# A change to a kernel

A Trainium2 kernel in raw Bass. Each change is traced through the code before it is run; then its result is given, and at the end why.

## The inputs

From the reference program:

~~~python
kernel_name = 'mk_seq_preln_d1_jaxref_r4_89ed1e'
_drawn_inputs = setup_inputs
def setup_inputs(seed: int=0):
    np.random.seed(seed)
    _w = jnp.asarray
    def _L0_attn_setup():
        import jax, jax.numpy as jnp
        import numpy as np
        ALPHA = 1.2
        A = 1.0
        BANDWIDTH = 1.0
        D_INTRINSIC = 2
        SPHERE_RADIUS = 1.0
        NUM_HEADS = 16
        HIDDEN = 256
        HEAD_DIM = HIDDEN // NUM_HEADS
        EPS = 1e-07
        def _l2norm(t):
            n = jnp.sqrt(jnp.sum(t * t, axis=-1, keepdims=True))
            return t / jnp.maximum(n, 1e-12)
        key = jax.random.key(seed)
        k1, k2, k3, k4, k5 = jax.random.split(key, 5)
        B, S = (2, 512)
        scale = 0.02
        return {'x': jax.random.normal(k1, (B, S, HIDDEN), dtype=jnp.float32), 'w_qkv': jax.random.normal(k2, (3 * HIDDEN, HIDDEN), dtype=jnp.float32) * scale, 'b_qkv': jnp.zeros((3 * HIDDEN,), dtype=jnp.float32), 'w_out': jax.random.normal(k3, (HIDDEN, HIDDEN), dtype=jnp.float32) * scale, 'b_out': jnp.zeros((HIDDEN,), dtype=jnp.float32)}
    _L0_attn_in = _L0_attn_setup()
    def _L0_ffn_setup():
        import jax, jax.numpy as jnp
        import numpy as np
        TOP_K = 2
        key = jax.random.key(seed)
        ks = jax.random.split(key, 8)
        B, S, D = (2, 512, 256)
        N_r, N_s = (16, 2)
        u = jax.random.normal(ks[0], (B, S, D), dtype=jnp.float32)
        centroids = jax.random.normal(ks[1], (N_r, D), dtype=jnp.float32)
        expert_biases = jnp.zeros((N_r,), dtype=jnp.float32)
        Wr = jax.random.normal(ks[2], (N_r, D, D), dtype=jnp.float32) * (1.0 / np.sqrt(D))
        br = jax.random.normal(ks[3], (N_r, D), dtype=jnp.float32) * 0.01
        Ws = jax.random.normal(ks[4], (N_s, D, D), dtype=jnp.float32) * (1.0 / np.sqrt(D))
        bs = jax.random.normal(ks[5], (N_s, D), dtype=jnp.float32) * 0.01
        return {'u': u, 'centroids': centroids, 'expert_biases': expert_biases, 'Wr': Wr, 'br': br, 'Ws': Ws, 'bs': bs}
    _L0_ffn_in = _L0_ffn_setup()
    _d = {'L0_attn_x': _L0_attn_in['x'], 'L0_attn_w_qkv': _L0_attn_in['w_qkv'], 'L0_attn_b_qkv': _L0_attn_in['b_qkv'], 'L0_attn_w_out': _L0_attn_in['w_out'], 'L0_attn_b_out': _L0_attn_in['b_out'], 'L0_ffn_centroids': _L0_ffn_in['centroids'], 'L0_ffn_expert_biases': _L0_ffn_in['expert_biases'], 'L0_ffn_Wr': _L0_ffn_in['Wr'], 'L0_ffn_br': _L0_ffn_in['br'], 'L0_ffn_Ws': _L0_ffn_in['Ws'], 'L0_ffn_bs': _L0_ffn_in['bs']}
    _x0 = _d['L0_attn_x']
    _d['L0_attn_x'] = jax.random.normal(jax.random.fold_in(jax.random.key(seed), 1), (2, 2048, 256), dtype=_x0.dtype)
    del _x0
    return _d
def setup_inputs(seed=0):
    import zlib
    import numpy as np
    out = dict(_drawn_inputs(seed))
    spreads = {'L0_attn_b_qkv': (0.0, 0.1),
     'L0_attn_b_out': (0.0, 0.1),
     'L0_ffn_expert_biases': (0.0, 0.8)}
    factors = {'L0_attn_w_qkv': 8.0, 'L0_ffn_br': 8.0, 'L0_ffn_bs': 8.0}
    for name, (base, spread) in spreads.items():
        noise = np.random.default_rng([zlib.crc32(name.encode()), seed]).standard_normal(out[name].shape)
        drawn = base * np.exp(spread * noise) if base else spread * noise
        out[name] = jnp.asarray(drawn.astype(out[name].dtype))
    for name, factor in factors.items():
        out[name] = (out[name] * factor).astype(out[name].dtype)
    return out
~~~

## The kernel

This version passes the check below. Parts that the changes do not touch are left out, as marked.

~~~python
import concourse.bass as bass
from concourse import mybir
from contextlib import ExitStack
def pre_ln_arccos_attention_moe_kernel(nc, x, w_qkv, b_qkv, w_out, b_out, centroids, expert_biases,
                                       Wr, br, Ws, bs, out):
    fp32 = mybir.dt.float32
    bf16 = mybir.dt.bfloat16
    ALU = mybir.AluOpType
    ACT = mybir.ActivationFunctionType
    AX = mybir.AxisListType
    B, S, D = x.shape
    P = 128
    HD = 16
    H = D // HD
    NH = B * H
    KT = S // P
    BT = KT // 2
    NB = 2 * NH
    KC = D // P
    NR = Wr.shape[0]
    NS = Ws.shape[0]
    G = 4
    NG = B * S // (G * P)
    GPB = NG // B
    GT = G * P
    PI = 3.141592653589793
    CLIP = 1.0 - 1e-7
    POWER = -2.0 - 1.2
# ... lines 29 to 32 left out
    qk_parts = nc.dram_tensor("qk_parts", (2, 3, NH, HD, S), bf16, kind="Internal").ap()
    head_out = nc.dram_tensor("head_out", (NH, 4, 32, 512), fp32, kind="Internal").ap()
    row_scale = nc.dram_tensor("row_scale", (NH, 4, 512), fp32, kind="Internal").ap()
    NE = NR + 1
    NC = (NE + 1) // 2
    NX = NR + NS
    expert_w = nc.dram_tensor("expert_w", (NC, P, KC, 2 * D), fp32, kind="Internal").ap()
    ctx = ExitStack()
    with ctx:
        def sb(name, shape, dt):
            return ctx.enter_context(nc.sbuf_tensor(name, shape, dt))
        def pb(name, shape, dt):
            return ctx.enter_context(nc.psum_tensor(name, shape, dt))
        def sem(name):
# ... lines 47 to 55 stand in the diff
        cen_t = sb("cen_t", [P, KC, NR], fp32)
        NBIAS = 4 * D + NR
        bias3 = sb("bias3", [3, NBIAS], bf16)
        ones3 = sb("ones3", [3, P], bf16)
        be_rows = sb("be_rows", [NX, D], fp32)
        order = sb("order", [P, NR], fp32)
        rows2 = sb("rows2", [P, 2, D], fp32)
        u2_t = sb("u2_t", [P, 2, KC, P], fp32)
        gate2 = sb("gate2", [P, 2, NX], fp32)
        gate2_t = sb("gate2_t", [NX, 2, P], fp32)
        small2 = sb("small2", [P, 256], fp32)
        ident = sb("ident", [P, P], fp32)
        identb = sb("identb", [P, P], bf16)
        consts = sb("consts", [P, 4], fp32)
        one_c, theta_c, eps_c = consts[:, 0:1], consts[:, 1:2], consts[:, 2:3]
# ... lines 71 to 87 left out
        psum = pb("psum", [P, 8, 512], fp32)
        banks = [psum[:, i, :] for i in range(8)]
# ... lines 90 to 144 left out
        stack_in = sem("stack_in")
        dve_step = sem("dve_step")
        un_step = sem("un_step")
        def wait(engine, semaphore, value):
            if not isinstance(value, int) or value > 0:
                engine.wait_ge(semaphore, value)
        held = sem("held")
        def hold(engine, semaphore, value):
            engine.wait_ge(semaphore, value)
            engine.sem_inc(held, 1)
# ... lines 155 to 176 left out
        def load_stacks(sp, k, h):
            head, buf = 2 * k + h, h % 2
            row = 0
            for part, times in ((0, 3), (1, 3), (2, 2)):
                for _ in range(times):
                    sp.dma_start(stacks[row:row + HD, 0, buf, :],
                                 qk_parts[0, part, bass.ds(head, 1), :, :].rearrange("o d s -> (o d) s")
                                 ).then_inc(stack_in, 16)
                    row += HD
            for row, n in ((0, 3), (3, 3), (6, 2)):
                sp.dma_start(stacks[row * HD:(row + n) * HD, 1, buf, :],
                             qk_parts[1, 0:n, bass.ds(head, 1), :, :].rearrange("p o d s -> (p o) d s")
                             ).then_inc(stack_in, 16)
        with nc.Block() as block:
            @block.gpsimd
            def _(pool):
# ... lines 193 to 197 left out
                nc.gpsimd.memset(ident[:, :], 0.0).then_inc(made, 1)
                nc.gpsimd.memset(identb[:, :], 0.0).then_inc(made, 1)
                nc.gpsimd.memset(ones3[:, :], 1.0).then_inc(made, 1)
                nc.gpsimd.memset(one_c, 1.0).then_inc(made, 1)
                nc.gpsimd.memset(theta_c, 1.0 + PI / 2).then_inc(made, 1)
                nc.gpsimd.memset(eps_c, LN_EPS).then_inc(made, 1)
                nc.gpsimd.memset(vp[:, :, :], 0.0).then_inc(made, 1)
# ... lines 205 to 307 left out
            def _(dve):
# ... lines 309 to 316 left out
                def centre(k, m):
                    g = 2 * k + m
                    dve.wait_ge(sd_ok, g + 1)
                    nc.vector.reciprocal(rstd, sd).then_inc(dve_step, 1)
                    dve.wait_ge(dve_step, g * (G + 1) + G + 1)
                    wait(dve, xt_ps, (g - 1) * KC)
                    for j in range(G):
                        nc.vector.tensor_scalar(xn[m % 2][:, j, :], xin[m % 2][:, j, :], mv[:, j, 0:1],
                                                rstd[:, j:j + 1], ALU.subtract, ALU.mult).then_inc(x_used, 1)
                def sums(k, j):
                    t = 2 * G * k + j
                    dve.wait_ge(sq_ok, t + 1)
                    wait(dve, norm_ok, t - 1)
                    nc.vector.reduce_sum(ssum[j % 2], sq[j % 2].rearrange("p (h d) -> p h d", d=HD),
                                         AX.X).then_inc(ss_ok, 1)
                def unit(k, j):
# ... lines 333 to 336 left out
                    nc.vector.reciprocal(rnorm[j % 2], norm[j % 2]).then_inc(un_step, 1)
                    dve.wait_ge(un_step, t * 2 + 2)
                    wait(dve, hi_ok, t - 1)
                    nc.vector.tensor_tensor(qn[j % 2].rearrange("p (h d) -> p h d", d=HD),
                                            ps_qk[j % 2].rearrange("p (h d) -> p h d", d=HD),
                                            rnorm[j % 2].unsqueeze(2).broadcast_to([P, 2 * H, HD]),
                                            ALU.mult).then_inc(qn_ok, 1)
                def remainder(k, j):
                    t = 2 * G * k + j
                    dve.wait_ge(hi_ok, t + 1)
                    wait(dve, low_ok, t - 1)
# ... lines 348 to 353 left out
                def evacuate(k, j):
                    dve.wait_ge(pt1_ps, 2 * G * k + j + 1)
                    if j % G == 0:
                        wait(dve, parts_out[j // G % 2], (k + j // (2 * G)) * 192 + 1)
# ... lines 358 to 387 left out
            def _(pe):
                pe.wait_ge(made, 11 + NR)
                pe.wait_ge(w_in, 16)
                for i in range(8):
# ... lines 392 to 395 left out
                    for kc in range(KC):
                        if i < 6:
                            last = nc.tensor.transpose(banks[i % 2][:, kc * P:(kc + 1) * P],
                                                       w_nat[:, i, kc * P:(kc + 1) * P], ident[:, :])
                        elif i == 6:
                            for oc in range(KC):
                                last = nc.tensor.transpose(banks[0][:, (kc * KC + oc) * P:(kc * KC + oc + 1) * P],
                                                           wo_nat[:, oc, kc * P:(kc + 1) * P], ident[:, :])
                        else:
                            last = nc.tensor.transpose(banks[1][:, kc * NR:(kc + 1) * NR],
                                                       cen_nat[:, kc * P:(kc + 1) * P], ident[0:NR, 0:NR])
                    last.then_inc(w_ps, 1)
# ... lines 408 to 410 left out
                def rows_t(k, m):
                    g = 2 * k + m
                    pe.wait_ge(x_used, g * G + G)
                    wait(pe, xt_ok, g * KC)
                    for c in range(KC):
                        for j in range(G):
                            last = nc.tensor.transpose(ps_xt[c][:, j * P:(j + 1) * P],
                                                       xn[m % 2][:, j, c * P:(c + 1) * P], ident[:, :])
                        last.then_inc(xt_ps, 1)
                def project(k, j):
# ... lines 421 to 423 left out
                    wait(pe, qn_ok, t - 1)
                    wait(pe, v_ok, t - 1)
                    q = j % G * P
                    for dst, a, b in ((ps_qk[j % 2], 0, 2 * D), (ps_v[j % 2], 2 * D, 3 * D)):
# ... lines 428 to 430 left out
                        mm = nc.tensor.matmul(dst, ones3[:, :], bias3[:, a:b], start=False, stop=True)
                    mm.then_inc(qk_ps, 1)
                def parts_rows(k, j):
                    t = 2 * G * k + j
                    pe.wait_ge(low_ok, t + 1)
                    for half, (ok, ps) in enumerate(((pt0_ok, pt0_ps), (pt1_ok, pt1_ps))):
                        wait(pe, ok, t)
                        for b in range(8 * half, 8 + 4 * half):
                            mm = nc.tensor.transpose(ps_pt[half][:, (b - 8 * half) * P:(b - 8 * half + 1) * P],
                                                     parts[j % 4][:, b // 4, b % 4 * P:(b % 4 + 1) * P],
                                                     identb[:, :])
                        mm.then_inc(ps, 1)
                def slot(k, j):
                    on(parts_rows, k, j - 4)
                    on(project, k, j)
                    if j % G == 2 and real(k, j + G - 2):
                        rows_t(k, j // G + 1)
                rows_t(0, 0)
# ... lines 449 to 463 stand in the diff
        nc_ok = sem("nc_ok")
        vp_ok = sem("vp_ok")
        sum_ps = sem("sum_ps")
        sum_ok = sem("sum_ok")
        head_stored = sem("head_stored")
        LOADS = 11 * 16
        LAST = NB // 4 - 1
        SIDE = (LAST + 1) // 2
        assert B == 2 and LAST + 1 - SIDE == KT // 2
        room = V[:, 0:H, :, :].rearrange("p a b c -> p (a b c)")
        at[0] = 0
        we_t = [carve([KC, D if c == NC - 1 else 2 * D]) for c in range(NC)]
        assert at[0] <= BT * S
# ... lines 477 to 482 left out
        ps_misc = banks[7]
        e_nat = rows2
        e_other = u2_t[:, :, :, :].rearrange("p h c n -> p (h c n)").rearrange("p (k n) -> p k n", k=KC)
        e_t = e_other
# ... lines 487 to 490 left out
                n *= d
            v = small2[:, cut[0]:cut[0] + n]
            cut[0] += n
            return v.rearrange("p (a d) -> p a d", a=2) if dims else v
        s_stat, s_mean = small(6), small(2)
# ... lines 496 to 502 stand in the diff
        et_ok = sem("et_ok")
        et_out = sem("et_out")
        side_sums = sem("side_sums")
        side_scl_ok = sem("side_scl_ok")
        side_scl_out = sem("side_scl_out")
# ... lines 508 to 520 left out
        side_g_ps = sem("side_g_ps")
        side_gt = sem("side_gt")
        side_w = [sem(f"side_w{i}") for i in range(3)]
        side_e_ps = sem("side_e_ps")
        side_e_ok = sem("side_e_ok")
# ... lines 526 to 533 stand in the diff
            for m in range(4):
                emit(0, m, "weights" if m == 3 else "")
            with engine.Fori(1, WEIGHTS) as k:
                for m in range(4):
                    emit(k, m, "weights")
            with engine.Fori(WEIGHTS, SIDE) as k:
                for m in range(4):
                    emit(k, m, "")
            for m in range(4):
                emit(SIDE, m, "tail")
            with engine.Fori(SIDE + 1, LAST) as k:
                for m in range(4):
                    emit(k, m, "tail")
            for m in range(4):
                emit(LAST, m, "tail")
        def expert(k, m):
            return 0 if isinstance(k, int) and k == 0 else 4 * (k - 1) + m + 1
        def has(k, m):
            return not (isinstance(k, int) and 4 * k + m >= NB)
        with nc.Block() as block:
            @block.sync
            def _(sp):
# ... lines 556 to 560 left out
                def side_rows(k):
# ... lines 562 to 566 left out
                    for c in range(KC):
                        sp.dma_start(side_raw[:, c, :], head_out[c * 8:(c + 1) * 8, bass.ds(t2 // 2, 1), 0:HD, q].rearrange(
                            "h o r s -> (h o) r s")).then_inc(side_in, 16)
                        sp.dma_start(side_scale[:, c, :],
                                     row_scale[c * 8:(c + 1) * 8, bass.ds(t2 // 2, 1), q].broadcast_to(
                                         [8, HD, 2 * P])).then_inc(side_in, 16)
                    sp.dma_start(rows2[:, :, :], x_rows[bass.ds(t2 * 2 * P, 2 * P), :].rearrange(
                        "(j p) d -> p j d", p=P)).then_inc(side_in, 16)
                def side_before(k, m):
                    if m == 0 and isinstance(k, int) and k == SIDE:
                        sp.wait_ge(head_stored, H * 16)
                        sp.wait_ge(et_out, NE * 16)
                        for dst, r in ((side_den, HD), (side_nrow, HD + 1)):
                            sp.dma_start(dst, head_out[0:H, :, r, :].rearrange("h j s -> (h j) s")
                                         ).then_inc(side_sums, 16)
                        sp.wait_ge(side_scl_ok, 1)
                        sp.dma_start(row_scale[0:H, :, :].rearrange("h j s -> (h j) s"), side_scl
                                     ).then_inc(side_scl_out, 16)
                        sp.wait_ge(side_scl_out, 16)
                        for c in range(3):
# ... lines 587 to 599 stand in the diff
                        hold(sp, side_e_ok, (k - SIDE + 1) * 2 * NE)
                        sp.dma_start(out_rows[bass.ds((k - SIDE) * 2 * P, 2 * P), :].rearrange(
                            "(j p) d -> p j d", p=P), rows2[:, :, :]).then_inc(side_out, 16)
                def emit(k, m, beside):
                    n = 4 * k + m
                    if beside == "tail":
                        side_before(k, m)
                    if beside == "weights":
                        if isinstance(k, int) and k == 0:
                            for e, dst in enumerate((e_nat[:, :, :], e_other)):
                                sp.dma_start(dst, Ws[e].rearrange("(c p) d -> p c d", p=P)).then_inc(en_in, 16)
                        else:
                            sp.dma_start(e_nat[:, :, :], Wr[bass.ds(4 * (k - 1) + m, 1), :, :].rearrange(
                                "o (c p) d -> p (o c) d", p=P)).then_inc(en_in, 16)
                    if isinstance(k, int) and n == NB - 1:
                        sp.wait_ge(sum_ps, (NB - 1) * BT)
                        for c in range(NC):
# ... lines 617 to 623 stand in the diff
                        hold(sp, sum_ok, head + 1)
                        sp.dma_start(head_out[bass.ds(head, 1)].rearrange("o j r s -> (o j r) s"),
                                     evac[:, :]).then_inc(head_stored, 16)
                    if beside == "weights":
                        hold(sp, et_ok, expert(k, m) + 1)
                        if isinstance(k, int) and k == 0:
                            dst = expert_w[NC - 1, :, :, 0:D]
                        else:
                            dst = expert_w[bass.ds(2 * (k - 1) + m // 2, 1), :, :, m % 2 * D:(m % 2 + 1) * D].rearrange(
                                "o p k n -> (o p) k n")
                        sp.dma_start(dst, e_t).then_inc(et_out, 16)
                    if beside == "tail":
                        side_after(k, m)
                periods(sp, emit)
                sp.wait_ge(head_stored, NH * 16)
                sp.wait_ge(side_out, KT // 2 * 16)
            @block.tensor
            def _(pe):
                def cosines(dst, m, i, q0, n):
                    buf = m // 2 % 2
# ... lines 644 to 664 stand in the diff
                    mm.then_inc(sum_ps, 1)
                def side_chunks(k, a, b):
                    for c in range(a, b):
                        pe.wait_ge(side_w[c % 3], ((k - SIDE) * 3 + c // 3 + 1) * 16)
                        wide = D if c == NC - 1 else 2 * D
                        for h in range(2):
                            wait(pe, side_e_ok, (k - SIDE) * 2 * NE + (4 * c + 2 * h - 2 if c else h - 1))
                            dst = ps_side[h][:, 0:wide]
                            for kc in range(KC):
                                mm = nc.tensor.matmul(dst, u2_t[:, h, kc, :], w_ring[c % 3][:, kc, 0:wide],
                                                      start=(kc == 0), stop=(kc == KC - 1 and wide == 2 * D))
                            if wide == D:
                                mm = nc.tensor.matmul(dst, gate2_t[:, h, :], be_rows[:, :], start=False, stop=True)
                            mm.then_inc(side_e_ps, 1)
                def side_work(k, m):
                    t2 = k - SIDE
                    if m == 0:
                        pe.wait_ge(side_attn, t2 + 1)
                        for h in range(2):
# ... lines 684 to 687 left out
                            mm = nc.tensor.matmul(dst, ones3[:, :], bias3[:, 3 * D:4 * D], start=False, stop=True)
                        mm.then_inc(side_y, 1)
                    if m == 1:
                        pe.wait_ge(side_u_ok, (t2 + 1) * 2)
                        for h in range(2):
                            for c in range(KC):
                                mm = nc.tensor.transpose(ps_misc[:, (h * KC + c) * P:(h * KC + c + 1) * P],
                                                         side_u[:, h, c * P:(c + 1) * P], ident[:, :])
                        mm.then_inc(side_u_ps, 1)
                        pe.wait_ge(side_ut, t2 + 1)
                        for h in range(2):
                            dst = ps_misc[:, h * NR:(h + 1) * NR]
                            for c in range(KC):
                                nc.tensor.matmul(dst, u2_t[:, h, c, :], cen_t[:, c, :], start=(c == 0), stop=False)
                            mm = nc.tensor.matmul(dst, ones3[:, :], bias3[:, 4 * D:NBIAS], start=False, stop=True)
                        mm.then_inc(side_l_ps, 1)
                    if m == 2:
                        pe.wait_ge(side_gate, t2 + 1)
# ... lines 706 to 781 stand in the diff
                    steps[0] = steps[0] + 1
                    ins.then_inc(side_step, 1)
                    dve.wait_ge(side_step, steps[0])
                def side_scales():
                    dve.wait_ge(side_sums, 32)
                    link(nc.vector.reciprocal(side_nrow, side_nrow))
                    link(nc.vector.tensor_tensor(side_den, side_den, side_nrow, ALU.mult))
                    link(nc.vector.tensor_scalar_max(side_den, side_den, TINY))
                    link(nc.vector.reciprocal(side_den, side_den))
                    nc.vector.tensor_tensor(side_scl, side_den, side_nrow, ALU.mult).then_inc(side_scl_ok, 1)
                def side_residual(k):
                    t2 = k - SIDE
                    dve.wait_ge(side_in, (t2 + 1) * 80)
                    nc.vector.tensor_tensor(side_raw, side_raw, side_scale, ALU.mult).then_inc(side_attn, 1)
# ... lines 796 to 804 left out
                def side_normal(k):
# ... lines 806 to 811 left out
                    for h in range(2):
                        nc.vector.tensor_scalar(side_u[:, h, :], rows2[:, h, :], s_mean[:, h, 0:1],
                                                s_inv[:, h:h + 1], ALU.subtract, ALU.mult).then_inc(side_u_ok, 1)
# ... lines 815 to 825 left out
                def side_choose(k):
# ... lines 827 to 841 left out
                    nc.vector.tensor_tensor(gate2[:, :, 0:NR], s_exp, s_first, ALU.mult).then_inc(side_gate, 1)
# ... lines 843 to 845 left out
                def side_gather(k, a, b):
                    t2 = k - SIDE
                    for c in range(a, b):
                        for h in range(2):
                            dve.wait_ge(side_e_ps, t2 * 2 * NC + 2 * c + h + 1)
                            if c == NC - 1:
                                nc.vector.tensor_tensor(rows2[:, h, :], ps_side[h][:, 0:D], rows2[:, h, :],
                                                        ALU.add).then_inc(side_e_ok, 1)
                                continue
                            for e in (2 * c, 2 * c + 1):
                                nc.vector.scalar_tensor_tensor(rows2[:, h, :], ps_side[h][:, e % 2 * D:(e % 2 + 1) * D],
                                                               gate2[:, h, e:e + 1], rows2[:, h, :],
                                                               ALU.mult, ALU.add).then_inc(side_e_ok, 1)
                                dve.wait_ge(side_e_ok, t2 * 2 * NE + 4 * c + 2 * h + e % 2 + 1)
                def side_work(k, m):
                    if m == 0:
                        side_residual(k)
                    if m == 1:
# ... lines 864 to 927 stand in the diff
                            square(k, m + 2, i)
                hold(pool, square_ok, BT)
                for i in range(BT):
                    square(0, 1, i)
                periods(pool, emit)
            @block.scalar
# ... lines 934 to 964 stand in the diff
                        act.wait_ge(side_log, k - SIDE + 1)
                        nc.scalar.activation(s_inv, s_log, ACT.Exp, scale=-0.5).then_inc(side_inv, 1)
                    if beside == "tail" and m == 2:
# ... lines 968 to 978 stand in the diff
        nrow = carve([256])
        scl = carve([256])
        raw = carve([KC, GT])
        scale_b = carve([KC, GT])
# ... lines 983 to 1044 left out
        with nc.Block() as block:
            @block.gpsimd
            def _(pool):
                for g in gate:
                    nc.gpsimd.memset(g[:, NR:NX], 1.0 / NS).then_inc(t_made, 1)
            @block.sync
            def _(sp):
                halves = [(slice(a * 4 * H, (a + 1) * 4 * H), slice(a * 256, (a + 1) * 256)) for a in range(2)]
# ... lines 1053 to 1060 left out
                def load_scales(k):
                    for c in range(KC):
                        sp.dma_start(scale_b[:, c, :], row_scale[H + c * 8:H + c * 8 + 8, bass.ds(k, 1), :].broadcast_to(
                            [8, HD, 512])).then_inc(raw_in, 16)
# ... lines 1065 to 1074 left out
                def store(k, j):
                    hold(sp, e_ok, (k * G + j + 1) * STEPS)
                    sp.dma_start(out_rows[bass.ds(((k + GPB) * G + j) * P, P), :], acc[j % 2][:, 0, :]).then_inc(rows_out, 16)
                    hold(sp, rows_out, (k * G + j + 1) * 16)
                def emit(k):
                    last = isinstance(k, int) and k == GPB - 1
# ... lines 1081 to 1092 left out
            def _(pe):
                pe.wait_ge(t_in, NC * 16)
                pe.wait_ge(t_made, 2)
                def y(k, j):
                    t = k * G + j
                    pe.wait_ge(attn_ok, t + 1)
                    wait(pe, x1_ok, t)
# ... lines 1100 to 1104 left out
                def u_rows(k, j):
                    t = k * G + j
                    pe.wait_ge(u_ok, t + 1)
                    wait(pe, ut_ok, t)
                    for c in range(KC):
                        mm = nc.tensor.transpose(ps_u[:, c * P:(c + 1) * P], u[:, c * P:(c + 1) * P], ident[:, :])
                    mm.then_inc(u_ps, 1)
                def logits(k, j):
                    t = k * G + j
                    pe.wait_ge(ut_ok, t + 1)
                    wait(pe, exp_ok, t)
# ... lines 1116 to 1118 left out
                def gates(k, j):
                    t = k * G + j
                    pe.wait_ge(gate_ok, t + 1)
                    wait(pe, gt_ok, t)
                    nc.tensor.transpose(ps_g[0:NX, 0:P], gate[j % 2], ident[:, :]).then_inc(g_ps, 1)
                def experts(k, j, c):
                    wait(pe, e_ok, (k * G + j) * STEPS + (-4, -2, -1, 2, 4, 6, 8, 10, 12)[c])
                    wide = 2 * D if c < NR // 2 else D
                    dst = ps_e[c % 3][:, 0:wide]
                    for kc in range(KC):
                        mm = nc.tensor.matmul(dst, u_t[j % 2][:, kc, :], we_t[c][:, kc, :],
                                              start=(kc == 0), stop=(kc == KC - 1 and wide == 2 * D))
                    if wide == D:
                        pe.wait_ge(gt_ok, k * G + j + 1)
                        mm = nc.tensor.matmul(dst, gate_t[j % 2], be_rows[:, :], start=False, stop=True)
# ... lines 1134 to 1186 left out
            def _(dve):
# ... lines 1188 to 1245 left out
                def gather(k, j, c):
# ... lines 1247 to 1256 left out
                    for h in range(2):
# ... lines 1258 to 1264 left out
                        own = odd if h else even
# ... lines 1266 to 1323 left out
~~~

## The check

Each version is built for the chip and then run in the instruction-level simulator with its race detector on. The run must end, and the outputs must be finite and agree with the reference within bounds. A version can fail by a data race, a semaphore race, a deadlock, NaN or inf, wrong values, a read of memory that it has not written, or a refusal by the build. The simulator fills memory that was never written with NaN and refuses most reads of bytes that still belong to an earlier tile.

## Change 1, to the kernel above

~~~diff
--- before.py
+++ after.py
@@ -47,9 +47,8 @@
             return ctx.enter_context(nc.semaphore(name))
         X = sb("X", [P, 2, BT, S], fp32)
         V = sb("V", [P, NH, KT, HD], fp32)
-        cosc = sb("cosc", [P, 2, S], fp32)
         stacks = sb("stacks", [P, 2, 2, S], bf16)
-        vp = sb("vp", [P, 4, 32], fp32)
+        vp = sb("vp", [P, BT, 32], fp32)
         ncol = sb("ncol", [P, BT], fp32)
         evac = sb("evac", [P, 512], fp32)
         wo_t = sb("wo_t", [P, KC, D], fp32)
@@ -449,15 +448,15 @@
                 slots(pe, slot)
         nc.disable_value_cache = True
         ps_sum = banks[0]
-        ps_clip = banks[1:3]
-        ps_mult = banks[3:5]
-        clip_ps = sem("clip_ps")
-        clip_ok = sem("clip_ok")
+        CW = 1024
+        PER = S // CW
+        ps_cos = [psum[:, 1 + 2 * b:3 + 2 * b, :].rearrange("p a b -> p (a b)") for b in range(2)]
+        cos_ps = sem("cos_ps")
+        cos_ok = sem("cos_ok")
         square_ok = sem("square_ok")
         log_ok = sem("log_ok")
-        recip_ok = sem("recip_ok")
-        mult_ps = sem("mult_ps")
-        mult_ok = sem("mult_ok")
+        half_ok = sem("half_ok")
+        sums_ok = sem("sums_ok")
         atan_ok = sem("atan_ok")
         log2_ok = sem("log2_ok")
         score_ok = sem("score_ok")
@@ -496,7 +495,7 @@
         s_log, s_inv, s_tmp = small(), small(), small()
         s_top, s_sum, s_max = small(), small(), small()
         s_exp, s_eq, s_first, s_left = small(NR), small(NR), small(NR), small(NR)
-        CH2 = 4
+        CHUNKS = {2: (0, 4), 3: (4, NC)}
         en_in = sem("en_in")
         en_sum = sem("en_sum")
         et_ps = sem("et_ps")
@@ -526,8 +525,18 @@
         side_out = sem("side_out")
         side_step = sem("side_step")
         t_in = sem("t_in")
-        BEFORE, AFTER = (4, 5), (6, 7)
-        RECIP_STARTS = (0, 1, 2, 4, 6)
+        LOG_PIECES = ((0, 4), (4, 8))
+        HALF_PIECES = ((0, 2), (2, 4), (4, 6), (6, 8))
+        ATAN_PIECES = ((0, 4), (4, 6), (6, 8))
+        EXP_PIECES = ((0, 4), (4, 8))
+        def clips(n, i):
+            if isinstance(n, int) and n == 1:
+                return PER * (BT + i + 1)
+            return n * 2 * BT * PER + PER * (i + 1)
+        def mults(n, i):
+            if isinstance(n, int) and n == 0:
+                return PER * (2 * BT + i + 1)
+            return n * 2 * BT * PER + PER * (BT + i + 1)
         WEIGHTS = 1 + NR // 4
         assert NS == 2 and NR % 4 == 0 and WEIGHTS < SIDE
         def periods(engine, emit):
@@ -587,13 +596,16 @@
                             side_chunk(k, c)
                     if m == 0:
                         side_rows(k)
-                def side_after(k, m):
+                def side_chunks(k, m):
                     if m == 2:
-                        for c in range(3, CH2 + 3):
+                        for c in range(3, 7):
                             side_chunk(k, c)
                     if m == 3:
-                        for c in range(CH2 + 3, NC):
+                        for c in range(7, NC):
                             side_chunk(k, c)
+                def side_after(k, m):
+                    side_chunks(k, m)
+                    if m == 3:
                         if not (isinstance(k, int) and k == LAST):
                             for c in range(3):
                                 side_chunk(k + 1, c)
@@ -617,7 +629,7 @@
                             sp.dma_start(we_t[c], expert_w[c, :, :, 0:D if c == NC - 1 else 2 * D]).then_inc(t_in, 16)
                     if m % 2 == 0:
                         if has(k, m + 4):
-                            hold(sp, mult_ok, (n + 2) * 4 * BT)
+                            hold(sp, cos_ok, mults(n + 1, BT - 1))
                             load_stacks(sp, k, m // 2 + 2)
                     else:
                         head = 2 * k + m // 2
@@ -644,21 +656,22 @@
                     keys = (m % 2 * BT + i) * P
                     return nc.tensor.matmul(dst, stacks[:, 1, buf, keys:keys + P],
                                             stacks[:, 0, buf, q0:q0 + n], start=True, stop=True)
+                def pieces(m, i, first):
+                    for j in range(PER):
+                        wait(pe, cos_ok, first + j - 1)
+                        for q in range(0, CW, 512):
+                            mm = cosines(ps_cos[j % 2][:, q:q + 512], m, i, j * CW + q, 512)
+                        mm.then_inc(cos_ps, 1)
                 def clip(k, m, i):
-                    for j in range(4):
-                        wait(pe, clip_ok, ((4 * k + m) * BT + i) * 4 + j - 1)
-                        cosines(ps_clip[j % 2], m, i, j * 512, 512).then_inc(clip_ps, 1)
+                    pieces(m, i, clips(4 * k + m, i) - PER)
                 def mult(k, m, i):
-                    for j in range(4):
-                        wait(pe, mult_ok, ((4 * k + m) * BT + i) * 4 + j - 1)
-                        cosines(ps_mult[j % 2], m, i, j * 512, 512).then_inc(mult_ps, 1)
+                    pieces(m, i, mults(4 * k + m, i) - PER)
                 def add(k, m, i):
-                    t = (4 * k + m) * BT + i
-                    pe.wait_ge(vp_ok, t + 1)
+                    pe.wait_ge(vp_ok, (4 * k + m) * 2 + i // 4 + 1)
                     if m % 2 == 0 and i == 0:
                         wait(pe, sum_ok, 2 * k + m // 2)
                     for j in range(4):
-                        mm = nc.tensor.matmul(ps_sum[32 * j:32 * j + 32, :], vp[:, i % 4, :],
+                        mm = nc.tensor.matmul(ps_sum[32 * j:32 * j + 32, :], vp[:, i, :],
                                               X[:, m % 2, i, j * 512:(j + 1) * 512],
                                               start=(m % 2 == 0 and i == 0), stop=(m % 2 == 1 and i == BT - 1),
                                               tile_position=(0, 32 * j))
@@ -706,76 +719,79 @@
                         for h in range(2):
                             mm = nc.tensor.transpose(ps_misc[0:NX, h * P:(h + 1) * P], gate2[:, h, :], ident[:, :])
                         mm.then_inc(side_g_ps, 1)
-                        side_chunks(k, 0, CH2)
                     if m == 3:
                         pe.wait_ge(side_gt, t2 + 1)
-                        side_chunks(k, CH2, NC)
+                def weights(k, m):
+                    if isinstance(k, int) and k == 0:
+                        pe.wait_ge(en_sum, 1)
+                    else:
+                        pe.wait_ge(en_in, (expert(k, m) + 2) * 16)
+                    for kc in range(KC):
+                        for oc in range(KC):
+                            mm = nc.tensor.transpose(ps_misc[:, (kc * KC + oc) * P:(kc * KC + oc + 1) * P],
+                                                     e_nat[:, oc, kc * P:(kc + 1) * P], ident[:, :])
+                    mm.then_inc(et_ps, 1)
                 def emit(k, m, beside):
-                    if m % 2 == 0 and has(k, m + 2):
-                        pe.wait_ge(stack_in, (2 * k + m // 2 + 2) * LOADS)
-                    for i in range(BT // 2):
-                        if has(k, m + 2):
-                            clip(k, m + 2, i)
-                        add(k, m, 2 * i)
-                        add(k, m, 2 * i + 1)
-                    if has(k, m + 2):
-                        for i in BEFORE:
-                            clip(k, m + 2, i)
                     if has(k, m + 1):
-                        for i in range(BT):
+                        mult(k, m + 1, 0)
+                    for i in range(BT):
+                        add(k, m, i)
+                    if has(k, m + 1):
+                        for i in range(1, BT):
                             mult(k, m + 1, i)
                     if has(k, m + 2):
-                        for i in AFTER:
+                        if m % 2 == 0:
+                            pe.wait_ge(stack_in, (2 * k + m // 2 + 2) * LOADS)
+                        for i in range(BT):
                             clip(k, m + 2, i)
                     if beside == "weights":
-                        if isinstance(k, int) and k == 0:
-                            pe.wait_ge(en_sum, 1)
-                        else:
-                            pe.wait_ge(en_in, (expert(k, m) + 2) * 16)
-                        for kc in range(KC):
-                            for oc in range(KC):
-                                mm = nc.tensor.transpose(ps_misc[:, (kc * KC + oc) * P:(kc * KC + oc + 1) * P],
-                                                         e_nat[:, oc, kc * P:(kc + 1) * P], ident[:, :])
-                        mm.then_inc(et_ps, 1)
+                        weights(k, m)
                     if beside == "tail":
                         side_work(k, m)
+                        side_chunks(k, *CHUNKS.get(m, (0, 0)))
                 pe.wait_ge(stack_in, 2 * LOADS)
-                for i in range(BT):
-                    clip(0, 0, i)
-                for i in range(BT // 2):
-                    clip(0, 1, i)
+                for n in range(2):
+                    for i in range(BT):
+                        clip(0, n, i)
                 for i in range(BT):
                     mult(0, 0, i)
-                    if i % 2:
-                        clip(0, 1, BT // 2 + i // 2)
                 periods(pe, emit)
             @block.vector
             def _(dve):
                 def clip(k, m, i):
-                    t = (4 * k + m) * BT + i
-                    wait(dve, square_ok, t - 1)
-                    for j in range(4):
-                        dve.wait_ge(clip_ps, t * 4 + j + 1)
-                        nc.vector.tensor_scalar(cosc[:, i % 2, j * 512:(j + 1) * 512], ps_clip[j % 2],
-                                                -CLIP, CLIP, ALU.max, ALU.min).then_inc(clip_ok, 1)
+                    n = 4 * k + m
+                    first = clips(n, i) - PER
+                    wait(dve, sum_ps, (n - 2) * BT + i + 1)
+                    for j in range(PER):
+                        dve.wait_ge(cos_ps, first + j + 1)
+                        nc.vector.tensor_scalar(X[:, m % 2, i, j * CW:(j + 1) * CW], ps_cos[j % 2],
+                                                -CLIP, CLIP, ALU.max, ALU.min).then_inc(cos_ok, 1)
                 def mult(k, m, i):
-                    t = (4 * k + m) * BT + i
-                    if i in RECIP_STARTS:
-                        dve.wait_ge(recip_ok, (4 * k + m) * len(RECIP_STARTS) + RECIP_STARTS.index(i) + 1)
-                    for j in range(4):
-                        dve.wait_ge(mult_ps, t * 4 + j + 1)
-                        part = X[:, m % 2, i, j * 512:(j + 1) * 512]
-                        nc.vector.tensor_tensor(part, ps_mult[j % 2], part, ALU.mult).then_inc(mult_ok, 1)
-                def values(k, m, i):
-                    t = (4 * k + m) * BT + i
-                    dve.wait_ge(score_ok, t + 1)
-                    wait(dve, sum_ps, t - 3)
-                    nc.vector.reciprocal(vp[:, i % 4, HD:HD + 1], ncol[:, i:i + 1]).then_inc(nc_ok, 1)
-                    dve.wait_ge(nc_ok, t + 1)
-                    nc.vector.tensor_scalar(vp[:, i % 4, 0:HD],
-                                            V[:, bass.ds(2 * k + m // 2, 1), m % 2 * BT + i, :].rearrange(
-                                                "p o d -> p (o d)"),
-                                            vp[:, i % 4, HD:HD + 1], None, ALU.mult).then_inc(vp_ok, 1)
+                    n = 4 * k + m
+                    first = mults(n, i) - PER
+                    for piece, (a, b) in enumerate(HALF_PIECES):
+                        if i == a:
+                            dve.wait_ge(half_ok, n * len(HALF_PIECES) + piece + 1)
+                    for j in range(PER):
+                        dve.wait_ge(cos_ps, first + j + 1)
+                        part = X[:, m % 2, i, j * CW:(j + 1) * CW]
+                        nc.vector.tensor_tensor(part, ps_cos[j % 2], part, ALU.mult).then_inc(cos_ok, 1)
+                def values(k, m, piece, own):
+                    n = 4 * k + m
+                    a, b = EXP_PIECES[piece]
+                    dve.wait_ge(score_ok, n * len(EXP_PIECES) + piece + 1)
+                    if own:
+                        nc.vector.reduce_sum(ncol[:, a:b], X[:, m % 2, a:b, :], AX.X).then_inc(sums_ok, 1)
+                    else:
+                        dve.sem_inc(sums_ok, 1)
+                    dve.wait_ge(sums_ok, n * len(EXP_PIECES) + piece + 1)
+                    wait(dve, sum_ps, (n - 1) * BT + b)
+                    nc.vector.reciprocal(vp[:, a:b, HD:HD + 1].rearrange("p t o -> p (t o)"), ncol[:, a:b]).then_inc(nc_ok, 1)
+                    dve.wait_ge(nc_ok, n * len(EXP_PIECES) + piece + 1)
+                    nc.vector.tensor_tensor(vp[:, a:b, 0:HD],
+                                            V[:, bass.ds(2 * k + m // 2, 1), m % 2 * BT + a:m % 2 * BT + b, :].rearrange(
+                                                "p o t d -> p (o t) d"),
+                                            vp[:, a:b, HD:HD + 1].broadcast_to([P, b - a, HD]), ALU.mult).then_inc(vp_ok, 1)
                 SCALE_STEPS, PAIR_STEPS = 4, 24
                 steps = [0]
                 def link(ins):
@@ -864,64 +880,53 @@
                         side_normal(k)
                     if m == 2:
                         side_choose(k)
-                        side_gather(k, 0, CH2)
-                    if m == 3:
-                        side_gather(k, CH2, NC)
+                def weights(k, m):
+                    shared = isinstance(k, int) and k == 0
+                    if shared:
+                        dve.wait_ge(en_in, 32)
+                        nc.vector.tensor_tensor(e_nat[:, :, :], e_nat[:, :, :], e_other, ALU.add).then_inc(en_sum, 1)
+                    dve.wait_ge(et_ps, expert(k, m) + 1)
+                    wait(dve, et_out, expert(k, m) * 16)
+                    nc.vector.tensor_scalar(e_t, ps_misc.rearrange("p (k n) -> p k n", k=KC),
+                                            1.0 / NS if shared else 1.0, None, ALU.mult).then_inc(et_ok, 1)
                 def emit(k, m, beside):
-                    for i in range(BT // 2):
-                        values(k, m, 2 * i)
-                        values(k, m, 2 * i + 1)
-                        if has(k, m + 2):
-                            clip(k, m + 2, i)
-                    if has(k, m + 2):
-                        for i in BEFORE:
-                            clip(k, m + 2, i)
+                    for piece in range(len(EXP_PIECES)):
+                        values(k, m, piece, beside != "tail" or piece == 0)
                     if has(k, m + 1):
                         for i in range(BT):
                             mult(k, m + 1, i)
-                    if beside == "tail" and isinstance(k, int) and k == SIDE and m == 0:
-                        side_scales()
-                        assert steps[0] == SCALE_STEPS
-                    if has(k, m + 2):
-                        for i in AFTER:
-                            clip(k, m + 2, i)
                     if m % 2 == 1:
                         head = 2 * k + m // 2
                         dve.wait_ge(sum_ps, (head + 1) * KT)
                         wait(dve, head_stored, head * 16)
                         nc.vector.tensor_copy(evac[:, :], ps_sum).then_inc(sum_ok, 1)
+                    if has(k, m + 2):
+                        for i in range(BT):
+                            clip(k, m + 2, i)
                     if beside == "weights":
-                        shared = isinstance(k, int) and k == 0
-                        if shared:
-                            dve.wait_ge(en_in, 32)
-                            nc.vector.tensor_tensor(e_nat[:, :, :], e_nat[:, :, :], e_other, ALU.add).then_inc(en_sum, 1)
-                        dve.wait_ge(et_ps, expert(k, m) + 1)
-                        wait(dve, et_out, expert(k, m) * 16)
-                        nc.vector.tensor_scalar(e_t, ps_misc.rearrange("p (k n) -> p k n", k=KC),
-                                                1.0 / NS if shared else 1.0, None, ALU.mult).then_inc(et_ok, 1)
+                        weights(k, m)
                     if beside == "tail":
-                        if m == 0 and not (isinstance(k, int) and k == SIDE):
+                        if m == 0 and isinstance(k, int) and k == SIDE:
+                            side_scales()
+                            assert steps[0] == SCALE_STEPS
+                        elif m == 0:
                             steps[0] = SCALE_STEPS + (k - SIDE) * PAIR_STEPS
                         side_work(k, m)
+                        side_gather(k, *CHUNKS.get(m, (0, 0)))
                         if m == 3 and isinstance(k, int) and k == SIDE:
                             assert steps[0] == SCALE_STEPS + PAIR_STEPS
-                for i in range(BT):
-                    clip(0, 0, i)
-                for i in range(BT // 2):
-                    clip(0, 1, i)
+                for n in range(2):
+                    for i in range(BT):
+                        clip(0, n, i)
                 for i in range(BT):
                     mult(0, 0, i)
-                    if i % 2:
-                        clip(0, 1, BT // 2 + i // 2)
                 periods(dve, emit)
             @block.gpsimd
             def _(pool):
                 def square(k, m, i):
-                    t = (4 * k + m) * BT + i
-                    pool.wait_ge(clip_ok, t * 4 + 4)
-                    wait(pool, sum_ps, t - 2 * BT + 1)
-                    nc.gpsimd.tensor_tensor(X[:, m % 2, i, :], cosc[:, i % 2, :], cosc[:, i % 2, :],
-                                            ALU.mult).then_inc(square_ok, 1)
+                    pool.wait_ge(cos_ok, clips(4 * k + m, i))
+                    own = X[:, m % 2, i, :]
+                    nc.gpsimd.tensor_tensor(own, own, own, ALU.mult).then_inc(square_ok, 1)
                 def emit(k, m, beside):
                     if has(k, m + 2):
                         for i in range(BT):
@@ -934,31 +939,43 @@
             def _(act):
                 def tiles(m, a, b):
                     return X[:, m % 2, a:b, :]
-                def sines(k, m):
+                def logs(k, m):
                     n = 4 * k + m
-                    act.wait_ge(square_ok, n * BT + BT)
-                    own = tiles(m, 0, BT)
-                    nc.scalar.activation(own, own, ACT.Ln, bias=one_c, scale=-1.0).then_inc(log_ok, 1)
-                    for a, b in zip(RECIP_STARTS, RECIP_STARTS[1:] + (BT,)):
-                        act.wait_ge(log_ok, n + 1)
+                    for a, b in LOG_PIECES:
+                        act.wait_ge(square_ok, n * BT + b)
                         own = tiles(m, a, b)
-                        nc.scalar.activation(own, own, ACT.Sigmoid, scale=-0.5).then_inc(recip_ok, 1)
-                    for a, b in ((0, 4), (4, 6), (6, 8)):
-                        act.wait_ge(mult_ok, (n * BT + b) * 4)
+                        nc.scalar.activation(own, own, ACT.Ln, bias=one_c, scale=-1.0).then_inc(log_ok, 1)
+                def halves(k, m):
+                    n = 4 * k + m
+                    act.wait_ge(log_ok, (n + 1) * len(LOG_PIECES))
+                    for a, b in HALF_PIECES:
+                        own = tiles(m, a, b)
+                        nc.scalar.activation(own, own, ACT.Sigmoid, scale=-0.5).then_inc(half_ok, 1)
+                def angles(k, m):
+                    n = 4 * k + m
+                    for a, b in ATAN_PIECES:
+                        act.wait_ge(cos_ok, mults(n, b - 1))
                         own = tiles(m, a, b)
                         nc.scalar.activation(own, own, ACT.Arctan).then_inc(atan_ok, 1)
-                def scores(k, m):
+                def scores(k, m, beside):
                     n = 4 * k + m
                     nc.scalar.preload_act_table_set("natural_log_exp_and_others")
-                    act.wait_ge(atan_ok, n * 3 + 3)
+                    act.wait_ge(atan_ok, (n + 1) * len(ATAN_PIECES))
                     own = tiles(m, 0, BT)
                     nc.scalar.activation(own, own, ACT.Ln, bias=theta_c, scale=-2.0).then_inc(log2_ok, 1)
-                    for i in range(BT):
-                        act.wait_ge(log2_ok, n + 1)
-                        nc.scalar.activation(X[:, m % 2, i, :], X[:, m % 2, i, :], ACT.Exp, scale=POWER,
-                                             accum_out=ncol[:, i:i + 1]).then_inc(score_ok, 1)
+                    act.wait_ge(log2_ok, n + 1)
+                    for piece, (a, b) in enumerate(EXP_PIECES):
+                        if beside != "tail" or piece == 0:
+                            own = tiles(m, a, b)
+                            nc.scalar.activation(own, own, ACT.Exp, scale=POWER).then_inc(score_ok, 1)
+                            continue
+                        act.wait_ge(vp_ok, n * len(EXP_PIECES))
+                        for i in range(a, b):
+                            own = X[:, m % 2, i, :]
+                            last = nc.scalar.activation(own, own, ACT.Exp, scale=POWER, accum_out=ncol[:, i:i + 1])
+                        last.then_inc(score_ok, 1)
                 def emit(k, m, beside):
-                    scores(k, m)
+                    scores(k, m, beside)
                     if beside == "tail" and m == 1:
                         act.wait_ge(side_var, (k - SIDE + 1) * 2)
                         nc.scalar.activation(s_log, s_mean[:, :, 1], ACT.Ln, bias=eps_c).then_inc(side_log, 1)
@@ -968,11 +985,16 @@
                         act.wait_ge(side_l_ok, k - SIDE + 1)
                         nc.scalar.activation(s_exp, s_exp, ACT.Exp).then_inc(side_exp, 1)
                     if has(k, m + 1):
-                        sines(k, m + 1)
+                        logs(k, m + 1)
+                        halves(k, m + 1)
+                        angles(k, m + 1)
                 for i in range(BT):
-                    act.wait_ge(clip_ok, i * 4 + 4)
-                    nc.scalar.activation(X[:, 0, i, :], cosc[:, i % 2, :], ACT.Square).then_inc(square_ok, 1)
-                sines(0, 0)
+                    act.wait_ge(cos_ok, clips(0, i))
+                    own = X[:, 0, i, :]
+                    nc.scalar.activation(own, own, ACT.Square).then_inc(square_ok, 1)
+                logs(0, 0)
+                halves(0, 0)
+                angles(0, 0)
                 periods(act, emit)
         at[0] = (KC * NC * 2 - KC) * D
         den = carve([256])
~~~

### Trace

1. The hunks in order:
 - Allocation: `cosc` goes (16 KiB per partition); `vp` grows from 4 to `BT` tiles (+512 B).
 - Names: `ps_cos` is two pairs of banks (1-2 and 3-4). `cos_ps`/`cos_ok` replace the four clip and mult semaphores; `half_ok` and `sums_ok` are new.
 - `CHUNKS`, the piece tuples, and the counting functions `clips`/`mults`.
 - SP: `side_after` is split; the stack reload now holds on `cos_ok`.
 - PE: `pieces`, `clip`, `mult` and `add` are rewritten. In `emit`, the `stack_in` wait moves behind `mult(k, m + 1, ...)`.
 - DVE: clip writes `X` directly, `values` runs by half, `weights` and the side work are reordered.
 - Pool: `square` works in place.
 - ACT: `sines` is split into `logs`, `halves`, `angles`; `scores` gets pieces and a tail form.

2. Sizes: S=2048, KT=16, BT=8, NH=32, NB=64, PER=2, NC=9, SIDE=8, LAST=15. Space falls, so no sum is needed. Each `ps_cos` pair is 1024 fp32, and each matmul writes 512 columns, which is one bank.

3. Do the counts match the issue order? PE starts with clip(0), clip(1), mult(0). `clips(0,i)` gives 2..16, `clips(1,i)` = 2(8+i+1) gives 18..32, and `mults(0,i)` gives 34..48. Period 0 follows: `mults(1,i)` = 32+16+2(i+1) is 50..64, `clips(2,i)` is 66..80. Period 61 ends with `clips(63,7)` = 2032, and period 62 runs `mults(63,i)` 2034..2048. DVE uses the same order. A register `k` has n of at least 5 there, so the special cases are integers only. The counts agree.

4. Can PE overwrite a pair that DVE still reads? `wait(pe, cos_ok, first + j - 1)`: piece number first+j reuses the pair of piece first+j-2, whose increment makes the count first+j-1, and `first` is always even. DVE reads the pair not being written, so no bank is shared at once.

5. X reuse: DVE clip of n+2 waits `(n - 2) * BT + i + 1` in its own numbering, so add(n,i) has read the tile. `square` waits for the count after both halves of its tile. `logs` waits on `square_ok`, `halves` on all of `log_ok`, DVE mult on `half_ok`, `angles` on `mults(n, b - 1)`. Each in-place step has a wait. Both Pool inputs lie in SBUF, so no PSUM rule is touched.

6. `vp` and `ncol`: at n=5, piece 1, DVE waits `sum_ps` ≥ 4·8+8=40, so adds of n=4 have read tiles 4..7; the reciprocal is followed by a wait on `nc_ok` before its value is used. PE waits `vp_ok` ≥ n·2+i//4+1. In the tail, ACT writes `ncol[:, 4:8]` after `vp_ok` ≥ 2n, which is after period n-1 read it. `dve.sem_inc(sums_ok, 1)` comes after the wait on the preceding piece's count, so the sequencer increment cannot overtake it. Columns 17..31 are covered by the full `memset` of `vp`.

7. Does anything form a cycle? ACT issues scores(n), then logs and halves of n+1; DVE issues values(n), then mult(n+1). PE issues mult(n+1,0) before the adds of n, and that needs only clips that DVE issued before values(n). At SIDE, SP waits `side_scl_ok`, which DVE gives after clip(34); clip(34) uses head 17, loaded at n=30. No cycle shows. The side semaphores produced in left-out lines keep their places relative to mult.

8. Next, the moved wait. Before, `emit` on PE began with `pe.wait_ge(stack_in, (2 * k + m // 2 + 2) * LOADS)`, ahead of mult(n+1). Now mult(n+1) comes first and the wait follows. LOADS is 176, for 11 DMAs. SP at even m does `hold(sp, cos_ok, mults(n + 1, BT - 1))`, then `load_stacks(sp, k, m // 2 + 2)`.
 - Startup: PE waits 352 for heads 0 and 1. The wait at n=0 repeats 352, already met.
 - n=0: SP passes `cos_ok` ≥ 64 and starts head 2 into buffer 0. These DMAs carry the count from 352 to 528.
 - n=2: PE issues adds(2) and mult(3), both free of head 2 (mult(3) uses head 1), then waits `stack_in` ≥ 528 and issues clip(4) from head 2.
 - SP at n=2 needs `cos_ok` ≥ mults(3,7) = 128, then starts head 3 with 11 more increments of 16.

9. What orders head 3's increments behind PE's wait for 528? `cos_ok` reaching 128 needs DVE's mult(3,7), which needs PE's mult(3,7), issued before the wait. So PE may still stand at the wait when SP starts head 3. In the old order mult(3) came behind that wait, so SP's hold implied it had been passed.

10. Could SP itself prove that head 2 landed? Its lines between are `hold(sp, sum_ok, head + 1)` for n=1, the `head_out` store, and the hold on `cos_ok`. None waits on `stack_in`. At n=2 `beside` is empty, so no `et_ok` hold exists; later holds on `et_ok` come after that period's load. Could the one SP queue order them? The Trainium skill's page on DMA bandwidth and descriptors says completion is not FIFO per issuing engine, and that two in-flight DMAs sharing a semaphore can let a count pass before the first has landed.

11. Thus 528 can be reached by, say, ten DMAs of head 2 and one of head 3. The same holds at a middle trip: n=20 waits 12·176=2112 for head 11, while head 12 starts after mult(21). In practice the old load has had about two periods to land, so values would likely be right; the ordering is nonetheless missing. If the wait passed early, clip(4) would read an unlanded buffer, a data race behind the semaphore fault.

12. Remaining places: `side_chunks` on SP keeps chunks 3..6 and 7..8 as `CH2` had them; `CHUNKS` gives PE and DVE the same 0..3 and 4..8. `steps` still counts 4 and then 24 per pair. Nothing further appears.

13. Weighing: arithmetic, buffers and deadlock all close. The first fault is the `stack_in` wait at n=2, which increments of two heads' loads can meet, on every schedule as an ordering question though rarely in timing. A semaphore race is forecast; some doubt remains whether the detector flags it when the loads land early.

Verdict before the run: it fails with a semaphore race (chance of passing: 24 in 100).

### Result

The version failed with a semaphore race.

~~~text
SemaphoreRace: SP (I-2312) increments semaphore 133:stack_in from 528 to 544 and is not ordered after PE (I-4170)'s wait for it >= 528, which can be met by SP (I-2296) (incremented it to 368), SP (I-2297) (incremented it to 384), SP (I-2298) (incremented it to 400), SP (I-2299) (incremented it to 416), SP (I-2300) (incremented it to 432), SP (I-2301) (incremented it to 448), SP (I-2302) (incremented it to 464), SP (I-2303) (incremented it to 480), SP (I-2304) (incremented it to 496), SP (I-2305) (incremented it to 512), SP (I-2306) (incremented it to 528) and also by SP (I-2297) (incremented it to 384), SP (I-2298) (incremented it to 400), SP (I-2299) (incremented it to 416), SP (I-2300) (incremented it to 432), SP (I-2301) (incremented it to 448), SP (I-2302) (incremented it to 464), SP (I-2303) (incremented it to 480), SP (I-2304) (incremented it to 496), SP (I-2305) (incremented it to
~~~

## Trying a fix

Steps 8 to 10 found this fault: PE's `stack_in` wait for 528 at n=2 counts head 2's eleven DMAs, 352 to 528. The message's increment from 528 to 544 is head 3's first, unordered behind `mult(3,7)`. The message is cut after a second set begins.

~~~diff
--- before.py
+++ after.py
@@ -737,10 +737,10 @@
                     for i in range(BT):
                         add(k, m, i)
+                    if m % 2 == 0 and has(k, m + 2):
+                        pe.wait_ge(stack_in, (2 * k + m // 2 + 2) * LOADS)
                     if has(k, m + 1):
                         for i in range(1, BT):
                             mult(k, m + 1, i)
                     if has(k, m + 2):
-                        if m % 2 == 0:
-                            pe.wait_ge(stack_in, (2 * k + m // 2 + 2) * LOADS)
                         for i in range(BT):
                             clip(k, m + 2, i)
~~~

PE now waits before `mult(n+1,1..7)`, so SP's hold on `mults(n + 1, BT - 1)` implies that the wait was passed, at every even period. The awaited head was released by the mults two periods earlier, so no cycle arises, at SIDE included. Counts and space do not change. What remains is a second fault that the race hid, perhaps in the new `ncol` or `vp_ok` handling or the side work. Chance of passing: 83 in 100.

The patched version passed the check.

The run confirms that the moved wait cures the race; no chip ran it. `mult(n+1,1..7)` now stands behind the wait, while the adds and `mult(n+1,0)` still stand before it. By the same rule one `stack_in` semaphore per buffer would do too, but that was not run.

"unordered behind `mult(3,7)`" is wrong: the increment is ordered behind that mult, not behind PE's wait. "at every even period" is too wide: SP's hold stands at even n up to 58. The feared second fault did not show.

## Why change 1 failed

For a wait for at least a count, an increment it did not count is safe if ordered after the wait or after the increments that it counted. This rule is the check's. Head 3's increments had neither order: SP's hold on `mults(3,7)` no longer implied PE's wait, and SP never waits for head 2 to land.

Before the change, PE's `emit` began with the wait, so SP's hold, then on `mult_ok` for `(n + 2) * 4 * BT`, could not pass first. On a chip `clip(4)` could read unlanded stacks; how often is not run.

The trace in hindsight. Steps 8 to 10 decided it and hold. The middle trip recounts too: 12·176 = 2112 at n=20. Step 7's "needs only clips" is false at n=0: there `mult(1,0)` waits for DVE's `mult(0,7)`, which DVE also issues before `values(0)`, so no cycle follows.

The result settles step 13's doubt whether the detector would flag it. Step 11's "about two periods to land" is a timing estimate, not run. Step 12's 24 steps per pair and step 7's remark on side semaphores rest partly on left-out lines; the patched version passed with both as they were.

To carry over. When a wait on a DMA semaphore shared by successive loads is moved past work on its engine, check whether the condition that releases the next load still implies that the wait has been passed, or else that the loads it counts have landed.
